# A change to a kernel

A Trainium2 kernel in raw Bass. Each change is traced through the code before it is run; then its result is given, and at the end why.

## The inputs

From the reference program:

~~~python
kernel_name = 'mk_gnn_preln_d2_gnn_r8_868b84'
~~~

The reference program's inputs, by name, type and shape:

~~~text
x: float32 [10000, 64]
src: int32 [160000]
dst: int32 [160000]
edge_attr_64: float32 [160000, 64]
L0_gnn_encW: float32 [64, 64]
L0_gnn_encb: float32 [64]
L0_gnn_eencW: float32 [64, 64]
L0_gnn_eencb: float32 [64]
L0_gnn_convW1: float32 [4, 64, 128]
L0_gnn_convb1: float32 [4, 128]
L0_gnn_convLnG: float32 [4, 128]
L0_gnn_convLnB: float32 [4, 128]
L0_gnn_convW2: float32 [4, 128, 64]
L0_gnn_convb2: float32 [4, 64]
L0_gnn_t: float32 [4]
L0_gnn_normG: float32 [4, 64]
L0_gnn_normB: float32 [4, 64]
L0_gnn_linW: float32 [64, 64]
L0_gnn_linb: float32 [64]
L1_gnn_WQ: float32 [64, 64]
L1_gnn_bQ: float32 [64]
L1_gnn_WK: float32 [64, 64]
L1_gnn_bK: float32 [64]
L1_gnn_WE: float32 [64, 64]
L1_gnn_bE: float32 [64]
L1_gnn_WV: float32 [64, 64]
L1_gnn_bV: float32 [64]
~~~

## The kernel

This version passes the check below. Parts that the changes do not touch are left out, as marked.

~~~python
from contextlib import ExitStack
import concourse.bass as bass
from concourse import mybir
N, E, D = 10000, 160000, 64
L, H = 4, 8
P = 128
EP = E // P
T = 25
NCH = EP // T
NPAIR = NCH // 2
NP = 125
NJ = N // NP
G = 8
NG = NJ // G
NGP = NG // 2
W = T + 1
WM = T + 2
HB = 128
HR = -(-N // HB)
BIG = 1.0e30
EPS, LN_EPS = 1e-7, 1e-5
C = 2
GATH = 16 * T
NGATH = 16 * G
INV_SQRT_HD = (D // H) ** -0.5
F32, I32, BF16 = mybir.dt.float32, mybir.dt.int32, mybir.dt.bfloat16
ALU, ACT, AX = mybir.AluOpType, mybir.ActivationFunctionType, mybir.AxisListType
def gnn_kernel(nc, a, out):
    ctx = ExitStack()
    with ctx:
        def sb(name, shape, dt=F32):
            return ctx.enter_context(nc.sbuf_tensor(name, shape, dt))
        def sem(name):
            return ctx.enter_context(nc.semaphore(name))
        def dram(name, shape, dt=F32):
            return nc.dram_tensor(name, shape, dt, kind="Internal").ap()
        def flat(t):
            return t[:, :, :].rearrange("p a b -> p (a b)")
        def groups(t, c):
            return t.rearrange("p (g c) -> p g c", c=c)
        xtab = dram("xtab", (N, D))
        kvtab = dram("kvtab", (N, 2 * D))
        qtab = dram("qtab", (N, D))
# ... lines 44 to 57 stand in the diff
        linw = sb("linw", [D + 1, D])
        kvqw = sb("kvqw", [D + 1, 3 * D])
        w1 = sb("w1", [D + 1, L * 2 * D])
        w1m = sb("w1m", [D + 1, L])
        w2 = sb("w2", [2 * D, L * D])
        b2 = sb("b2", [NP, L * D])
        w2m = sb("w2m", [2 * D, L])
        b2m = sb("b2m", [NP, L])
# ... lines 66 to 71 left out
        attr = [sb(f"attr{s}", [D + 1, T * P]) for s in range(2)]
        idx = [sb(f"idx{s}", [P, T], I32) for s in range(2)]
        kvg = [sb(f"kvg{s}", [P, T, 2 * D]) for s in range(2)]
        rows = [sb(f"rows{s}", [P, T, 2 * D]) for s in range(2)]
        zbuf = sb("zbuf", [P, D, T])
        mbuf = [sb(f"mbuf{s}", [P, D, T]) for s in range(2)]
        lbuf = sb("lbuf", [P, D, WM])
        flagx = sb("flagx", [P, D, WM])
        smax = sb("smax", [P, D, WM])
        wbuf = sb("wbuf", [P, D, T])
        ebuf = sb("ebuf", [P, D, W])
        fbuf = sb("fbuf", [P, D, W])
        mebuf = sb("mebuf", [P, D, W])
        dscan = sb("dscan", [P, D, W])
        nscan = sb("nscan", [P, D, W])
# ... lines 87 to 103 left out
        headnd = sb("headnd", [P, 2 * D])
        rcar = sb("rcar", [P, D])
        ab = sb("ab", [P, 2, D])
# ... lines 107 to 113 stand in the diff
        kvq = [groups(flat(rows[s])[0:NP, 2 * G * D:5 * G * D], 3 * D) for s in range(2)]
        recd = groups(flat(zbuf)[0:NP, 0:G * D], D)
        h0 = groups(flat(zbuf)[0:NP, G * D:2 * G * D], D)
        h0T = sb("h0T", [D + 1, G * P])
        sqb = groups(flat(mbuf[0])[0:NP, 0:2 * G * D], 2 * D)
        hn = groups(flat(mbuf[1])[0:NP, 0:2 * G * D], 2 * D)
        hrT = flat(wbuf)[:, 0:G * P]
        lnx = groups(flat(dscan)[0:NP, 0:G * D], D)
# ... lines 122 to 124 left out
        PS = ctx.enter_context(nc.psum_tensor("PS", [P, 4096], F32))
        ea = [PS[:, s * 2048:s * 2048 + T * D].rearrange("p (t c) -> p t c", c=D) for s in range(2)]
        psT = PS[0:D, 0:G * P].rearrange("p (g c) -> p g c", c=P)
        psH = PS[0:NP, 1024:2048].rearrange("p (g c) -> p g c", c=2 * D)
        psN = PS[:, 2048:3072].rearrange("p (g c) -> p g c", c=P)
        psX = PS[0:NP, 3072:3072 + G * D].rearrange("p (g c) -> p g c", c=D)
# ... lines 131 to 163 stand in the diff
        x_v = a["x"].rearrange("(p j) c -> p j c", p=NP)
        out_v = out.rearrange("(p j) c -> p j c", p=NP)
        xtab_v = xtab.rearrange("(p j) c -> p j c", p=NP)
        kvtab_v = kvtab.rearrange("(p j) c -> p j c", p=NP)
        qtab_v = qtab.rearrange("(p j) c -> p j c", p=NP)
        nd_v = ndrows[0:E, :].rearrange("(p e) c -> p e c", p=P)
        ms_v = msrows[0:E, :].rearrange("(p e) c -> p e c", p=P)
# ... lines 171 to 181 stand in the diff
        stored = [sem(f"stored{s}") for s in range(2)]
        ea_done, z_done, m_done, l_done, flag_done = (sem(n) for n in "ea_done z_done m_done l_done flag_done".split())
        s_done, w_done, hadd_done, hred_done, hmax_done, cs_done = (
            sem(n) for n in "s_done w_done hadd_done hred_done hmax_done cs_done".split())
        er_done, fr_done, e_done, f_done = (sem(n) for n in "er_done fr_done e_done f_done".split())
        me_done, d_done, n_done, cd_done, cn_done, rows_done = (
            sem(n) for n in "me_done d_done n_done cd_done cn_done rows_done".split())
# ... lines 189 to 195 stand in the diff
        rec_done, agg_done, h0_done, h0T_done, h0c_done, hw1_done, sq_done, ss_done, std_done, rstd_done = (
            sem(n) for n in "rec_done agg_done h0_done h0T_done h0c_done hw1_done sq_done ss_done std_done rstd_done".split())
        hn_done, hnT_done, hr_done, hw2_done, xadd_done = (
            sem(n) for n in "hn_done hnT_done hr_done hw2_done xadd_done".split())
        sq2_done, ss2_done, std2_done, rstd2_done, aff_done, xnew_done = (
            sem(n) for n in "sq2_done ss2_done std2_done rstd2_done aff_done xnew_done".split())
        p_ln, p_std, p_h, p_hT, p_hc, p_x, p_new = (
            sem(n) for n in "p_ln p_std p_h p_hT p_hc p_x p_new".split())
# ... lines 204 to 210 stand in the diff
            sem(n) for n in "q_hT q_hc q_lin q_x1 q_ln q_std q_h q_h2T q_h2c q_kvq q_kc".split())
        qs_in = [sem(f"qs_in{s}") for s in range(2)]
        ms_out = [sem(f"ms_out{s}") for s in range(2)]
        keep_done, qv_done, qsc_done, qc_done, kq_done, sr_done, c1_done, c2_done, ex_done, msg_done, ssc_done, sc_done, ro_done = (
            sem(n) for n in ("keep_done qv_done qsc_done qc_done kq_done sr_done c1_done c2_done ex_done msg_done "
# ... lines 216 to 222 stand in the diff
        LNK = 7
        BRK = 13
        NW = 20
        block = ctx.enter_context(nc.Block())
        held = {e: sem(f"held_{e}") for e in ("sp", "pool", "act", "pe", "dve")}
        def hold(eng, name):
# ... lines 229 to 236 stand in the diff
                (encw[0:D, :], a["encW"]), (encw[D:D + 1, :], a["encb"].unsqueeze(0)),
                (linw[0:D, :], a["linW"]), (linw[D:D + 1, :], a["linb"].unsqueeze(0)),
                (kvqw[0:D, 0:D], a["WK"]), (kvqw[D:D + 1, 0:D], a["bK"].unsqueeze(0)),
                (kvqw[0:D, D:2 * D], a["WV"]), (kvqw[D:D + 1, D:2 * D], a["bV"].unsqueeze(0)),
                (kvqw[0:D, 2 * D:3 * D], a["WQ"]), (kvqw[D:D + 1, 2 * D:3 * D], a["bQ"].unsqueeze(0)),
# ... lines 242 to 247 left out
            assert len(loads) == NW
            for dst, src in loads:
                sp.dma_start(dst, src).then_inc(w_in, 16)
            sp.dma_start(tcol[:, :], a["t"].partition_broadcast(P)).then_inc(w_in, 16)
# ... lines 252 to 287 stand in the diff
                sp.dma_start(xtab_v[:, bass.ds((j * 2 + s) * G, G), :], xnew[s]).then_inc(xnew_out[s], 16)
            with sp.Fori(0, L) as layer:
                with sp.Fori(0, NPAIR) as i:
# ... lines 291 to 318 stand in the diff
                load_x(q, q)
# ... lines 320 to 329 stand in the diff
            with sp.Fori(0, NPAIR) as i:
                for s in range(2):
                    c = sp.snap(i * 2 + s)
                    load_chunk(c, sp.snap(c + L * NCH), sp.snap(i + L * NPAIR), s)
                    sp.wait_ge(qv_done, c + 1)
# ... lines 335 to 354 stand in the diff
        def _(pool):
            pool.sem_inc(q_free, C)
            pool.memset(ident[:, :], 0.0).then_inc(pool_pro, 1)
            pool.memset(tri[:, :], 1.0).then_inc(pool_pro, 1)
            pool.iota(iota_i, pattern=[[1, HB]], base=0, channel_multiplier=0).then_inc(pool_pro, 1)
# ... lines 360 to 367 left out
            with pool.Fori(0, L) as layer:
# ... lines 369 to 382 left out
                pool.indirect_dma_start(headnd[:, :], None, ndrows,
                                        bass.IndirectOffsetOnAxis(ap=hidx[:, :], axis=0)).then_inc(head_in, 16)
                pool.wait_ge(br_dve, layer * BRK + BRK)
                hold(pool, "pool")
                pool.indirect_dma_start(ndrows, bass.IndirectOffsetOnAxis(ap=hidx[:, :], axis=0),
# ... lines 388 to 415 stand in the diff
            pool.indirect_dma_start(qhead[:, :], None, qtab,
                                    bass.IndirectOffsetOnAxis(ap=dsthead[:, :], axis=0)).then_inc(qhead_in, 16)
            with pool.Fori(0, NPAIR) as i:
                for s in range(2):
                    pool.wait_ge(idx_in[s], i * 16 + (16 + 16 * L * NPAIR))
# ... lines 421 to 425 left out
            for s in range(2):
                pool.wait_ge(ms_out[s], 16 * (NPAIR + 1))
            pool.indirect_dma_start(headnd[:, 0:D], None, msrows,
                                    bass.IndirectOffsetOnAxis(ap=hidx[:, :], axis=0)).then_inc(mhead_in, 16)
            pool.wait_ge(b_dve, 3)
# ... lines 431 to 444 stand in the diff
                act.sem_inc(x, C)
# ... lines 446 to 456 stand in the diff
                               start_f[:, bass.ds(c * T + 1, T)].unsqueeze(1).to_broadcast([P, D, T]),
                               ACT.Copy, scale=-BIG).then_inc(flag_done, 1)
                act.wait_ge(m_done, g + 1 + C)
# ... lines 460 to 471 left out
            def store_rows(c, g, u, s):
                act.wait_ge(n_done, g + 1 + C)
                act.wait_ge(stored[s], u * 16 + 16)
                act.activation(rows[s][:, :, 0:D].rearrange("p t c -> p c t"), nscan[:, :, 1:W], ACT.Copy)
                act.activation(rows[s][:, :, D:2 * D].rearrange("p t c -> p c t"), dscan[:, :, 1:W], ACT.Copy).then_inc(rows_done, 1)
                act.wait_ge(rows_done, g + 1 + C)
                act.dma_start(nd_v[:, bass.ds(c * T, T), :], rows[s][:, :, :]).then_inc(stored[s], 16)
            with act.Fori(0, L) as layer:
                g0 = act.snap(layer * NCH)
                u0 = act.snap(layer * NPAIR)
# ... lines 482 to 484 left out
                with act.Fori(0, NPAIR - 1) as i:
                    for s in range(2):
                        c = act.snap(i * 2 + s)
                        g = act.snap(g0 + c)
# ... lines 489 to 496 stand in the diff
                act.wait_ge(br_dve, layer * BRK + 4)
                act.activation(g12[:, :, :], g12[:, :, :], ACT.Exp).then_inc(br_act, 1)
                act.wait_ge(br_dve, layer * BRK + 10)
# ... lines 500 to 508 left out
                def normed():
                    for k in range(G):
                        ins = act.activation(hn[:, k, :], psH[:, k, :], ACT.Copy, scale=rstd[:, k:k + 1])
# ... lines 512 to 584 left out
            with act.Fori(0, NPAIR) as i:
                for s in range(2):
# ... lines 587 to 597 left out
                    act.activation(msout[s].rearrange("p t c -> p c t"), nscan[:, :, 1:W], ACT.Copy).then_inc(ro_done, 1)
                    act.wait_ge(ro_done, c + 1 + C)
                    act.dma_start(ms_v[:, bass.ds(c * T, T), :], msout[s]).then_inc(ms_out[s], 16)
# ... lines 601 to 607 stand in the diff
                    ins = pe.transpose(out[:, k, 0:NP], rows_[:, k, :], ident[0:NP, 0:NP])
                ins.then_inc(last, 1)
            pe.wait_ge(pool_pro, 6)
            pe.wait_ge(w_in, 16 * (NW + 5))
            with pe.Fori(0, NG) as q:
# ... lines 613 to 645 stand in the diff
                pe.transpose(psB, rows[1][:, T - 1, :], ident[:, :]).then_inc(br_pe, 1)
                pe.wait_ge(br_dve, layer * BRK + 6)
                pe.transpose(psA2, rsc[:, 0:P], ident[:, :])
# ... lines 649 to 652 left out
                def times_w1(q):
                    pe.wait_ge(h0c_done, q + 1)
                    for k in range(G):
                        ins = pe.matmul(psH[:, k, :], h0T[:, k * P:k * P + NP], w1[:, bass.ds(layer * (2 * D), 2 * D)], start=True, stop=True)
# ... lines 657 to 660 left out
                def times_w2(q):
# ... lines 662 to 664 left out
                    for k in range(G):
                        ins = pe.matmul(psX[:, k, :], hrT[:, k * P:k * P + NP], w2[:, bass.ds(layer * D, D)], start=True, stop=True)
# ... lines 667 to 687 left out
            def times_lin(q):
# ... lines 689 to 691 left out
                for k in range(G):
                    ins = pe.matmul(psX[:, k, :], h0T[:, k * P:k * P + NP], linw[:, :], start=True, stop=True)
# ... lines 694 to 697 left out
            def times_kvq(q):
# ... lines 699 to 701 left out
                for k in range(G):
                    ins = pe.matmul(psK[:, k, 0:3 * D], hrT[0:D + 1, k * P:k * P + NP], kvqw[:, :], start=True, stop=True)
# ... lines 704 to 725 left out
            pe.wait_ge(ro_done, NCH + C)
            pe.transpose(psA[0:D, :], msout[1][:, T - 1, :], ident[:, :]).then_inc(b_pe, 1)
            pe.wait_ge(b_dve, 1)
            pe.transpose(psB2[:, 0:D], xsc[0:D, 0:P], ident[0:D, 0:D]).then_inc(b_pe, 1)
# ... lines 730 to 736 stand in the diff
                v.sem_inc(o_out[s], 16)
                v.sem_inc(p_out[s], 16)
            chain = sem("dve_chain")
            count = [0, 0]
            def link(ins):
                count[0] += 1
                ins.then_inc(chain, 1)
                v.wait_ge(chain, count[0])
            def signal(ins):
                count[1] += 1
                ins.then_inc(dve_pro, 1)
                v.wait_ge(dve_pro, count[1])
# ... lines 749 to 767 stand in the diff
                v.wait_ge(steps, q * LNK + 1)
                v.tensor_scalar(mu[:, :], mu[:, :], 1.0 / D, None, ALU.mult).then_inc(steps, 1)
                v.wait_ge(steps, q * LNK + 2)
                v.tensor_tensor(lnx, x, mu[:, :].unsqueeze(2).to_broadcast([NP, G, D]), ALU.subtract).then_inc(steps, 1)
                v.wait_ge(steps, q * LNK + 3)
                v.tensor_tensor(lnsq, lnx, lnx, ALU.mult).then_inc(steps, 1)
                v.wait_ge(steps, q * LNK + 4)
                v.tensor_reduce(ss2[:, :], lnsq, AX.X, ALU.add).then_inc(steps, 1)
                v.wait_ge(std_sem, q + 1)
                v.reciprocal(rstd2[:, :], std2[:, :]).then_inc(steps, 1)
                v.wait_ge(steps, q * LNK + 6)
# ... lines 779 to 794 stand in the diff
            link(v.tensor_copy(dst_f, dst_i))
            v.tensor_copy(dsthead[:, :], dst_i[:, 0:1])
            link(v.tensor_copy(col[0], dprev))
            v.tensor_tensor(start_f[:, 1:EP], dst_f[:, 1:EP], dst_f[:, 0:EP - 1], ALU.not_equal)
# ... lines 799 to 807 left out
            v.tensor_copy(hidx[:, :], col[3])
            link(v.tensor_scalar(col[4], col[2], 0.0, None, ALU.is_equal))
            link(v.tensor_tensor(col[5], col[4], cont[:, :], ALU.mult))
            signal(v.tensor_copy(wbc, col[5].to_broadcast([P, P])))
# ... lines 812 to 855 stand in the diff
                v.wait_ge(cs_done, g + C)
                v.tensor_tensor(zbuf[:, :, :], ea[s].rearrange("p t c -> p c t"), xg[s].rearrange("p t c -> p c t"),
                                ALU.add).then_inc(z_done, 1)
# ... lines 859 to 875 left out
            def sums(g, s):
                v.wait_ge(f_done, g + 1 + C)
                v.wait_ge(cn_done, g + C)
                v.tensor_tensor(mebuf[:, :, 1:W], mbuf[s][:, :, :], ebuf[:, :, 1:W], ALU.mult).then_inc(me_done, 1)
                v.wait_ge(rows_done, g + C)
                v.tensor_tensor_scan(flat(dscan), flat(fbuf), flat(ebuf), 0.0, ALU.mult, ALU.add).then_inc(d_done, 1)
                v.wait_ge(me_done, g + 1 + C)
                v.tensor_tensor_scan(flat(nscan), flat(fbuf), flat(mebuf), 0.0, ALU.mult, ALU.add).then_inc(n_done, 1)
                v.wait_ge(d_done, g + 1 + C)
                v.tensor_copy(ebuf[:, :, 0], dscan[:, :, T]).then_inc(cd_done, 1)
                v.wait_ge(n_done, g + 1 + C)
                v.tensor_copy(mebuf[:, :, 0], nscan[:, :, T]).then_inc(cn_done, 1)
            with v.Fori(0, L) as layer:
                g0 = v.snap(layer * NCH)
                u0 = v.snap(layer * NPAIR)
                v.memset(lbuf[:, :, 0:1], -BIG)
                v.memset(ebuf[:, :, 0:1], 0.0)
# ... lines 893 to 900 stand in the diff
                    for s in range(2):
# ... lines 902 to 911 stand in the diff
                def bridge(ins):
                    step[0] += 1
                    ins.then_inc(br_dve, 1)
# ... lines 915 to 1068 left out
def kernel(x, src, dst, edge_attr_64, **w):
# ... lines 1070 to 1073 left out
    ins = {"x": x, "src": src, "dst": dst,
# ... lines 1075 to 1077 left out
        ins[n] = w["L0_gnn_" + n]
    for n in ("WQ", "bQ", "WK", "bK", "WE", "bE", "WV", "bV"):
        ins[n] = w["L1_gnn_" + n]
# ... lines 1081 to 1090 left out
~~~

## The check

Each version is built for the chip and then run in the instruction-level simulator with its race detector on. The run must end, and the outputs must be finite and agree with the reference within bounds. A version can fail by a data race, a semaphore race, a deadlock, NaN or inf, wrong values, a read of memory that it has not written, or a refusal by the build. The simulator fills memory that was never written with NaN and refuses most reads of bytes that still belong to an earlier tile. The race detector takes semaphore waits and drains, with what follows from them, as order. Queue order serves between TensorE's matmuls and transposes, except in the row-tile case below; on another engine it does not order a compute instruction's write after an earlier compute instruction's read, whatever the distance. It also counts as data races, when nothing orders them, two engines on one PSUM bank and 32-partition quadrant, reads included; two matmuls from different row tiles of one tiling mode into one bank and quadrant; and two Pool instructions in which different Q7 cores both read or both write the same 16 partitions, the cores being counted from each operand's start partition. A wait on an engine's compute instruction covers its earlier compute instructions. Most reads of SBUF or PSUM bytes last written under another tensor's name are refused, padding included.

## Change 1, to the kernel above

~~~diff
--- before.py
+++ after.py
@@ -44,14 +44,17 @@
         qstart = dram("qstart", (E, D))
         ndrows = dram("ndrows", (E + 1, 2 * D))
         msrows = dram("msrows", (E + 1, D))
-        endtab = dram("endtab", (NP, NJ), I32)
-        starttab = dram("starttab", (NP, NJ), I32)
         cnttab = dram("cnttab", (HR, HB))
         ident = sb("ident", [P, P])
         tri = sb("tri", [P, P])
         start_f = sb("start_f", [P, EP + 1])
         headneg = sb("headneg", [P, EP])
-        x_res = sb("x_res", [NP, NJ * D])
+        x_all = sb("x_all", [P, NJ * D])
+        x_res = x_all[0:NP, :]
+        endix = sb("endix", [NP, NJ], I32)
+        startix = sb("startix", [NP, NJ], I32)
+        counts = sb("counts", [HR, HB])
+        zeros = sb("zeros", [P, T * D // 4])
         eew = sb("eew", [D + 1, D])
         wew = sb("wew", [D + 1, D])
         encw = sb("encw", [D + 1, D])
@@ -107,7 +110,6 @@
         fixed = sb("fixed", [P, 2 * D])
         qhead = sb("qhead", [P, D])
         dsthead = sb("dsthead", [P, 1], I32)
-        nidx = [sb(f"nidx{s}", [NP, G], I32) for s in range(2)]
         nd = [kvg[s][0:NP, 0:G, :] for s in range(2)]
         xold = [groups(flat(rows[s])[0:NP, 0:G * D], D) for s in range(2)]
         xnew = [groups(flat(rows[s])[0:NP, G * D:2 * G * D], D) for s in range(2)]
@@ -131,33 +133,27 @@
         psK = PS[0:NP, 1024:1024 + G * 256].rearrange("p (g c) -> p g c", c=256)
         psA, psB = PS[:, 3712:3840], PS[:, 3840:3968]
         psA2, psB2 = PS[:, 1664:1792], PS[:, 1792:1920]
-        psHist = PS[0:HR, 3584:3584 + HB]
-        psOff = PS[0:NP, 3712:3713]
-        dst_i = flat(kvg[0])[:, 0:EP].bitcast(I32)
-        dst_f = flat(kvg[0])[:, EP:2 * EP]
-        ne_f = flat(kvg[1])[:, 0:EP]
-        tmp_i = flat(kvg[1])[:, EP:2 * EP].bitcast(I32)
-        hi_b = flat(rows[0])[:, 2560:2560 + EP // 2].bitcast(BF16)
-        lo_b = flat(rows[1])[:, 2560:2560 + EP // 2].bitcast(BF16)
+        psHist, psOff = PS[0:HR, 1664:1792], PS[0:NP, 1792:1793]
+        dst_i = flat(wbuf)[:, 0:EP].bitcast(I32)
+        dst_f = flat(mbuf[0])[:, 0:EP]
+        ne_f = flat(mbuf[1])[:, 0:EP]
+        tmp_i = flat(nscan)[:, 0:EP].bitcast(I32)
         iota_i = flat(smax)[:, 0:HB].bitcast(I32)
-        iota_b = flat(smax)[:, HB:HB + HB // 2].bitcast(BF16)
-        zero_b = flat(smax)[:, 2 * HB:2 * HB + HB // 2].bitcast(BF16)
-        pcol_i = flat(smax)[:, 3 * HB:3 * HB + 1].bitcast(I32)
-        col = [flat(smax)[:, 3 * HB + 1 + n:3 * HB + 2 + n] for n in range(8)]
-        dprev = flat(smax)[:, 3 * HB + 16:3 * HB + 17].bitcast(I32)
-        wbc = flat(smax)[:, 4 * HB:5 * HB]
-        oh_lo = [flat(b)[:, 0:T * HB // 2].bitcast(BF16).rearrange("p (t c) -> p t c", c=HB) for b in (ebuf, fbuf)]
-        oh_hi = [flat(b)[:, 0:T * HR // 2 + 1].bitcast(BF16)[:, 0:T * HR].rearrange("p (t c) -> p t c", c=HR)
-                 for b in (nscan, lbuf)]
-        cntbuf = flat(dscan)[0:HR, 0:HB]
-        cnt = flat(smax)[0:NP, 5 * HB:5 * HB + NJ]
-        cum = flat(smax)[0:NP, 6 * HB:6 * HB + NJ]
-        has = flat(smax)[0:NP, 7 * HB:7 * HB + NJ]
-        epos = flat(smax)[0:NP, 8 * HB:8 * HB + NJ]
-        epos_i = flat(smax)[0:NP, 9 * HB:9 * HB + NJ].bitcast(I32)
-        spos = flat(smax)[0:NP, 10 * HB:10 * HB + NJ]
-        spos_i = flat(smax)[0:NP, 11 * HB:11 * HB + NJ].bitcast(I32)
-        nrow = flat(smax)[0:1, 12 * HB:12 * HB + 2 * D]
+        pcol_i = flat(smax)[:, HB:HB + 1].bitcast(I32)
+        dprev = flat(smax)[:, HB + 1:HB + 2].bitcast(I32)
+        col = [flat(smax)[:, HB + 2 + n:HB + 3 + n] for n in range(6)]
+        wbc = flat(smax)[:, 2 * HB:3 * HB]
+        nrow = flat(smax)[0:1, 3 * HB:3 * HB + 2 * D]
+        used = [0]
+        def part(floats):
+            used[0] += floats
+            return x_all[:, used[0] - floats:used[0]]
+        oh_lo = part(T * HB // 2).bitcast(BF16).rearrange("p (t c) -> p t c", c=HB)
+        oh_hi = part(-(-T * HR // 2)).bitcast(BF16)[:, 0:T * HR].rearrange("p (t c) -> p t c", c=HR)
+        hi_b, lo_b = part(EP // 2).bitcast(BF16), part(EP // 2).bitcast(BF16)
+        iota_b = part(HB // 2).bitcast(BF16)
+        cnt, cum, has, epos, spos = (part(NJ)[0:NP, :] for n in range(5))
+        off = part(1)[0:NP, :]
         attrT = a["attrT"].rearrange("k (c m) -> k c m", c=NCH)
         src_v = a["src"].rearrange("(p e) -> p e", p=P)
         dst_v = a["dst"].rearrange("(p e) -> p e", p=P)
@@ -171,11 +167,12 @@
         qst_v = qstart.rearrange("(p e) c -> p (e c)", p=P)
         qst_t = qstart.rearrange("(p e) c -> p e c", p=P)
         cnt_v = cnttab.rearrange("a b -> (a b)")[0:N].rearrange("(p j) -> p j", p=NP)
-        x3 = x_res[:, :].rearrange("p (j c) -> p j c", c=D)
+        x3 = x_res.rearrange("p (j c) -> p j c", c=D)
         w_in, x_in, dst_in = sem("w_in"), sem("x_in"), sem("dst_in")
-        pool_pro, dve_pro, act_pro = sem("pool_pro"), sem("dve_pro"), sem("act_pro")
-        qzero, const_out, cnt_out, cnt_in, tab_out = (sem(n) for n in "qzero const_out cnt_out cnt_in tab_out".split())
-        dp_in, zero_done, onehots, hist, passT, offs = (sem(n) for n in "dp_in zero_done onehots hist passT offs".split())
+        pool_pro, dve_pro = sem("pool_pro"), sem("dve_pro")
+        qzero, const_out, cnt_out, cnt_in = (sem(n) for n in "qzero const_out cnt_out cnt_in".split())
+        dp_in, onehots, hist, counted, tables, passT, offs = (
+            sem(n) for n in "dp_in onehots hist counted tables passT offs".split())
         attr_in = [sem(f"attr_in{s}") for s in range(2)]
         idx_in = [sem(f"idx_in{s}") for s in range(2)]
         gathered = [sem(f"gathered{s}") for s in range(2)]
@@ -189,7 +186,6 @@
         reset_done, bias_done = sem("reset_done"), sem("bias_done")
         tail_done, br_pe, br_dve, br_act = (sem(n) for n in "tail_done br_pe br_dve br_act".split())
         head_in, head_out = sem("head_in"), sem("head_out")
-        nidx_in = [sem(f"nidx_in{s}") for s in range(2)]
         nd_in = [sem(f"nd_in{s}") for s in range(2)]
         xold_in = [sem(f"xold_in{s}") for s in range(2)]
         xnew_out = [sem(f"xnew_out{s}") for s in range(2)]
@@ -204,7 +200,6 @@
         p_out = [sem(f"p_out{s}") for s in range(2)]
         q_in = [sem(f"q_in{s}") for s in range(2)]
         q_free = sem("q_free")
-        q_idx = [sem(f"q_idx{s}") for s in range(2)]
         q_out = [sem(f"q_out{s}") for s in range(2)]
         q_sc = [sem(f"q_sc{s}") for s in range(2)]
         q_hT, q_hc, q_lin, q_x1, q_ln, q_std, q_h, q_h2T, q_h2c, q_kvq, q_kc = (
@@ -216,7 +211,6 @@
                              "ssc_done sc_done ro_done").split())
         qhead_in, a_reset = sem("qhead_in"), sem("a_reset")
         b_pe, b_dve, mhead_in, mhead_out = (sem(n) for n in "b_pe b_dve mhead_in mhead_out".split())
-        o_idx = [sem(f"o_idx{s}") for s in range(2)]
         o_in = [sem(f"o_in{s}") for s in range(2)]
         o_out = [sem(f"o_out{s}") for s in range(2)]
         o_done = sem("o_done")
@@ -229,8 +223,7 @@
             eng.sem_inc(held[name], 1)
         @block.sync
         def _(sp):
-            sp.dma_start(dst_i, dst_v).then_inc(dst_in, 16)
-            sp.dma_start(x_res[:, :], x_v.rearrange("p j c -> p (j c)")).then_inc(x_in, 16)
+            sp.dma_start(x_res, x_v.rearrange("p j c -> p (j c)")).then_inc(x_in, 16)
             loads = [
                 (eew[0:D, :], a["eencW"]), (eew[D:D + 1, :], a["eencb"].unsqueeze(0)),
                 (wew[0:D, :], a["WE"]), (wew[D:D + 1, :], a["bE"].unsqueeze(0)),
@@ -252,36 +245,25 @@
             for dst, src in ((ng, a["normG"]), (nb, a["normB"])):
                 sp.dma_start(dst[:, 0:(L - 1) * D], src[1:L, :].rearrange("l c -> (l c)").partition_broadcast(NP)).then_inc(w_in, 16)
                 sp.dma_start(dst[:, (L - 1) * D:], src[0, :].partition_broadcast(NP)).then_inc(w_in, 16)
+            sp.dma_start(dst_i, dst_v).then_inc(dst_in, 16)
             sp.wait_ge(dve_pro, 1)
             sp.dma_start(dprev[1:P, :], dst_v[0:P - 1, EP - 1:EP], allow_slow_non_contiguous=True).then_inc(dp_in, 16)
             sp.wait_ge(dve_pro, 2)
             sp.dma_start(ndrows[E:E + 1, :], nrow).then_inc(const_out, 16)
             sp.dma_start(msrows[E:E + 1, :], nrow[:, 0:D]).then_inc(const_out, 16)
+            with sp.Fori(0, NGP) as i:
+                for s in range(2):
+                    q = sp.snap(i * 2 + s)
+                    sp.wait_ge(p_new, q + 1 + C)
+                    sp.dma_start(xtab_v[:, bass.ds(q * G, G), :], xnew[s]).then_inc(p_out[s], 16)
             sp.wait_ge(dve_pro, 3)
-            with sp.Fori(0, NCH) as c:
-                sp.dma_start(qst_v[:, bass.ds(c * T * D, T * D)], flat(mebuf)[:, 0:T * D]).then_inc(qzero, 16)
-            with sp.Fori(0, NGP) as i:
-                for s in range(2):
-                    q = sp.snap(i * 2 + s)
-                    sp.wait_ge(p_new, q + 1)
-                    sp.dma_start(xtab_v[:, bass.ds(q * G, G), :], xnew[s]).then_inc(p_out[s], 16)
-            sp.wait_ge(dve_pro, 5)
-            sp.dma_start(cnttab, cntbuf).then_inc(cnt_out, 16)
-            sp.wait_ge(cnt_out, 16)
-            sp.dma_start(cnt, cnt_v).then_inc(cnt_in, 16)
-            sp.wait_ge(dve_pro, 7)
-            sp.dma_start(endtab, epos_i).then_inc(tab_out, 16)
-            sp.dma_start(starttab, spos_i).then_inc(tab_out, 16)
-            sp.wait_ge(tab_out, 32)
             def load_chunk(c, g, u, s):
                 sp.wait_ge(ea_done, g + 1)
                 sp.dma_start(attr[s][0:D, :], attrT[:, c, :]).then_inc(attr_in[s], 16)
                 sp.wait_ge(z_done, g + 1)
                 sp.dma_start(idx[s][:, :], src_v[:, bass.ds(c * T, T)]).then_inc(idx_in[s], 16)
             def load_group(layer, j, s):
-                u = sp.snap(layer * NGP + j)
-                sp.wait_ge(h0_done, u * 2 + s + 1)
-                sp.dma_start(nidx[s][:, :], endtab[:, bass.ds((j * 2 + s) * G, G)]).then_inc(nidx_in[s], 16)
+                sp.wait_ge(h0_done, layer * NG + (j * 2 + s + 1))
                 sp.dma_start(xold[s], xtab_v[:, bass.ds((j * 2 + s) * G, G), :]).then_inc(xold_in[s], 16)
             def store_group(layer, j, s):
                 sp.wait_ge(xnew_done, layer * NG + j * 2 + s + 1)
@@ -291,28 +273,29 @@
                     for s in range(2):
                         c = sp.snap(i * 2 + s)
                         load_chunk(c, sp.snap(layer * NCH + c), sp.snap(layer * NPAIR + i), s)
+                        with sp.If(layer < 1):
+                            sp.dma_start(qst_v[:, bass.ds(c * (T * D), T * D)].rearrange("p (n f) -> p n f", n=4),
+                                         zeros[:, :].unsqueeze(1).to_broadcast([P, 4, T * D // 4])).then_inc(qzero, 16)
+                with sp.If(layer < 1):
+                    sp.wait_ge(counted, NCH + C)
+                    sp.dma_start(cnttab, counts[:, :]).then_inc(cnt_out, 16)
+                    sp.wait_ge(cnt_out, 16)
+                    sp.dma_start(cnt, cnt_v).then_inc(cnt_in, 16)
                 for s in range(2):
                     sp.wait_ge(stored[s], layer * (16 * NPAIR) + 16 * (NPAIR + 1))
-                for j in range(3):
+                for j in range(4):
                     load_group(layer, j // 2, j % 2)
-                load_group(layer, 1, 1)
-                store_group(layer, 0, 0)
                 with sp.Fori(2, NGP) as j:
-                    load_group(layer, j, 0)
-                    store_group(layer, j - 2, 1)
-                    load_group(layer, j, 1)
-                    store_group(layer, j - 1, 0)
-                for j in range(NG - 3, NG):
+                    for s in range(2):
+                        load_group(layer, j, s)
+                        store_group(layer, j - 2, s)
+                for j in range(NG - 4, NG):
                     store_group(layer, j // 2, j % 2)
             def load_x(q, s):
                 sp.wait_ge(q_x1, q + 1)
                 hold(sp, "sp")
                 sp.dma_start(xold[s], xtab_v[:, bass.ds(q * G, G), :]).then_inc(q_in[s], 16)
                 sp.dma_start(xnew[s], x_v[:, bass.ds(q * G, G), :]).then_inc(q_in[s], 16)
-            def load_starts(q, s):
-                sp.wait_ge(q_free, q + 1)
-                hold(sp, "sp")
-                sp.dma_start(nidx[s][:, :], starttab[:, bass.ds(q * G, G)]).then_inc(q_idx[s], 16)
             for s in range(2):
                 sp.wait_ge(xnew_out[s], 16 * (L * NGP + 1))
             for q in range(2):
@@ -320,10 +303,7 @@
             with sp.Fori(0, NGP - 1) as i:
                 for s in range(2):
                     q = sp.snap(i * 2 + s)
-                    load_starts(q, s)
                     load_x(q + 2, s)
-            for q in (NG - 2, NG - 1):
-                load_starts(q, q % 2)
             for s in range(2):
                 sp.wait_ge(q_sc[s], NGP * NGATH)
                 sp.wait_ge(q_out[s], NGP * 32 + 32)
@@ -335,20 +315,10 @@
                     sp.dma_start(qs[s], qst_t[:, bass.ds(c * T, T), :]).then_inc(qs_in[s], 16)
             for s in range(2):
                 sp.wait_ge(ms_out[s], 16 * (NPAIR + 1))
-            def load_out(j, s):
-                sp.wait_ge(o_done, j * 2 + s + 1)
-                sp.dma_start(nidx[s][:, :], endtab[:, bass.ds((j * 2 + s) * G, G)]).then_inc(o_idx[s], 16)
-            def store_out(j, s):
-                sp.wait_ge(o_done, j * 2 + s + 1 + C)
-                sp.dma_start(out_v[:, bass.ds((j * 2 + s) * G, G), :], xnew[s]).then_inc(o_out[s], 16)
-            for s in range(2):
-                load_out(0, s)
-            with sp.Fori(0, NGP - 1) as j:
-                for s in range(2):
-                    store_out(j, s)
-                    load_out(j + 1, s)
-            for s in range(2):
-                store_out(NGP - 1, s)
+            with sp.Fori(0, NGP) as j:
+                for s in range(2):
+                    sp.wait_ge(o_done, j * 2 + s + 1 + C)
+                    sp.dma_start(out_v[:, bass.ds((j * 2 + s) * G, G), :], xnew[s]).then_inc(o_out[s], 16)
             for s in range(2):
                 sp.wait_ge(o_out[s], 16 * (NGP + 1))
         @block.gpsimd
@@ -388,28 +358,23 @@
                                         fixed[:, :], None).then_inc(head_out, 16)
                 pool.wait_ge(head_out, layer * 16 + 16)
                 hold(pool, "pool")
-                with pool.Fori(0, NGP) as j:
-                    for s in range(2):
-                        u = pool.snap(layer * NGP + j)
-                        pool.wait_ge(nidx_in[s], (u + 1) * 16)
-                        pool.wait_ge(h0_done, u * 2 + s + 1)
-                        hold(pool, "pool")
-                        for k in range(G):
-                            pool.indirect_dma_start(nd[s][:, k, :], None, ndrows,
-                                                    bass.IndirectOffsetOnAxis(ap=nidx[s][:, k:k + 1], axis=0)).then_inc(nd_in[s], 16)
+                for j in range(NG):
+                    pool.wait_ge(h0_done, layer * NG + (j + 1))
+                    hold(pool, "pool")
+                    for k in range(G):
+                        pool.indirect_dma_start(nd[j % 2][:, k, :], None, ndrows,
+                                                bass.IndirectOffsetOnAxis(ap=endix[:, j * G + k:j * G + k + 1], axis=0)).then_inc(nd_in[j % 2], 16)
                 for s in range(2):
                     pool.wait_ge(xnew_out[s], layer * (16 * NGP) + 16 * (NGP + 1))
             pool.wait_ge(qzero, 16 * NCH)
-            with pool.Fori(0, NGP) as i:
-                for s in range(2):
-                    pool.wait_ge(q_idx[s], i * 16 + 16)
-                    pool.wait_ge(q_kc, i * 2 + s + 1 + C)
-                    hold(pool, "pool")
-                    for k in range(G):
-                        pool.indirect_dma_start(qstart, bass.IndirectOffsetOnAxis(ap=nidx[s][:, k:k + 1], axis=0),
-                                                kvq[s][:, k, 2 * D:3 * D], None,
-                                                bounds_check=E - 1, oob_is_err=False).then_inc(q_sc[s], 16)
-                    pool.wait_ge(q_sc[s], i * NGATH + NGATH)
+            for j in range(NG):
+                pool.wait_ge(q_kc, j + 1 + C)
+                for k in range(G):
+                    pool.indirect_dma_start(qstart, bass.IndirectOffsetOnAxis(ap=startix[:, j * G + k:j * G + k + 1], axis=0),
+                                            kvq[j % 2][:, k, 2 * D:3 * D], None,
+                                            bounds_check=E - 1, oob_is_err=False).then_inc(q_sc[j % 2], 16)
+                if j:
+                    pool.wait_ge(q_sc[(j - 1) % 2], ((j - 1) // 2 + 1) * NGATH)
                     pool.sem_inc(q_free, 1)
             for s in range(2):
                 pool.wait_ge(q_out[s], NGP * 32 + 32)
@@ -431,14 +396,11 @@
             pool.indirect_dma_start(msrows, bass.IndirectOffsetOnAxis(ap=hidx[:, :], axis=0),
                                     fixed[:, 0:D], None).then_inc(mhead_out, 16)
             pool.wait_ge(mhead_out, 16)
-            with pool.Fori(0, NGP) as j:
-                for s in range(2):
-                    pool.wait_ge(o_idx[s], j * 16 + 16)
-                    pool.wait_ge(o_done, j * 2 + s + 1)
-                    hold(pool, "pool")
-                    for k in range(G):
-                        pool.indirect_dma_start(nd[s][:, k, 0:D], None, msrows,
-                                                bass.IndirectOffsetOnAxis(ap=nidx[s][:, k:k + 1], axis=0)).then_inc(o_in[s], 16)
+            for j in range(NG):
+                pool.wait_ge(o_done, j + 1)
+                for k in range(G):
+                    pool.indirect_dma_start(nd[j % 2][:, k, 0:D], None, msrows,
+                                            bass.IndirectOffsetOnAxis(ap=endix[:, j * G + k:j * G + k + 1], axis=0)).then_inc(o_in[j % 2], 16)
         @block.scalar
         def _(act):
             for x in (l_done, flag_done, er_done, fr_done, e_done, f_done, rows_done, qv_done, q_kc, ro_done):
@@ -446,11 +408,25 @@
             for s in range(2):
                 act.sem_inc(stored[s], 16)
                 act.sem_inc(ms_out[s], 16)
-            with act.Fori(0, NG) as q:
+            act.sem_inc(p_new, C)
+            def root(q):
                 act.wait_ge(p_ln, q * LNK + 5)
                 act.activation(std2[:, :], ss2[:, :], ACT.Sqrt, bias=epscol[0:NP, :], scale=1.0 / D).then_inc(p_std, 1)
-                act.wait_ge(p_hT, q + 1)
+            def encoded(q, u, s, following):
+                act.wait_ge(p_hT, q + 1 + C)
                 act.activation(h0T[0:D, :].rearrange("p (g c) -> p g c", c=P)[:, :, 0:NP], psT[:, :, 0:NP], ACT.Copy).then_inc(p_hc, 1)
+                if following:
+                    root(q + 1)
+                act.wait_ge(p_x, q + 1)
+                act.wait_ge(p_out[s], u * 16 + 16)
+                hold(act, "act")
+                act.activation(xnew[s], psX, ACT.Copy).then_inc(p_new, 1)
+            root(0)
+            with act.Fori(0, NGP - 1) as i:
+                for s in range(2):
+                    encoded(act.snap(i * 2 + s), i, s, True)
+            for s in range(2):
+                encoded(NG - 2 + s, NGP - 1, s, s == 0)
             def flags_and_logits(c, g, s, layer):
                 act.wait_ge(s_done, g + C)
                 act.activation(flagx[:, :, 1:T + 1],
@@ -489,8 +465,8 @@
                         flags_and_logits(c + 1, g + 1, 1 - s, layer)
                         store_rows(c, g, u0 + i, s)
                         exponentials(g + 1)
+                store_rows(NCH - 2, g0 + (NCH - 2), u0 + (NPAIR - 1), 0)
                 flags_and_logits(NCH - 1, g0 + (NCH - 1), 1, layer)
-                store_rows(NCH - 2, g0 + (NCH - 2), u0 + (NPAIR - 1), 0)
                 exponentials(g0 + (NCH - 1))
                 store_rows(NCH - 1, g0 + (NCH - 1), u0 + (NPAIR - 1), 1)
                 act.activation(tailr[:, :, :], smax[:, :, T].unsqueeze(1).to_broadcast([P, 2, D]), ACT.Copy).then_inc(tail_done, 1)
@@ -601,7 +577,7 @@
         @block.tensor
         def _(pe):
             pe.sem_inc(ea_done, C)
-            pe.sem_inc(hist, C)
+            pe.sem_inc(p_hT, C)
             def transposes(out, rows_, last):
                 hold(pe, "pe")
                 for k in range(G):
@@ -613,33 +589,36 @@
                 pe.wait_ge(p_h, q + 1)
                 transposes(psT, h0, p_hT)
                 pe.wait_ge(p_hc, q + 1)
+                pe.wait_ge(p_new, q + C)
+                hold(pe, "pe")
                 for k in range(G):
                     ins = pe.matmul(psX[:, k, :], h0T[:, k * P:k * P + NP], encw[:, :], start=True, stop=True)
                 ins.then_inc(p_x, 1)
             pe.wait_ge(dve_pro, 4)
             pe.matmul(psA, wbc, ident[:, :], start=True, stop=True).then_inc(passT, 1)
-            pe.wait_ge(zero_done, 1)
-            pe.matmul(psHist, zero_b[:, 0:HR], zero_b, start=True, stop=False)
-            with pe.Fori(0, NPAIR) as i:
-                for s in range(2):
-                    pe.wait_ge(onehots, i * 2 + s + 1 + C)
-                    for k in range(T):
-                        ins = pe.matmul(psHist, oh_hi[s][:, k, :], oh_lo[s][:, k, :], start=False, stop=False)
-                    ins.then_inc(hist, 1)
-            pe.matmul(psHist, zero_b[:, 0:HR], zero_b, start=False, stop=True).then_inc(hist, 1)
-            pe.wait_ge(dve_pro, 6)
-            pe.matmul(psOff, tri[0:NP, 0:NP], cum[:, NJ - 1:NJ], start=True, stop=True).then_inc(offs, 1)
             def edge_terms(g, u, s, weight):
                 pe.wait_ge(attr_in[s], u * 16 + 16)
                 pe.wait_ge(z_done, g + 1)
                 for k in range(T):
                     ins = pe.matmul(ea[s][:, k, :], attr[s][:, k * P:(k + 1) * P], weight[:, :], start=True, stop=True)
                 ins.then_inc(ea_done, 1)
-            pe.wait_ge(dve_pro, 8)
             with pe.Fori(0, L) as layer:
                 with pe.Fori(0, NPAIR) as i:
                     for s in range(2):
-                        edge_terms(pe.snap(layer * NCH + i * 2 + s), pe.snap(layer * NPAIR + i), s, eew)
+                        c = pe.snap(i * 2 + s)
+                        with pe.If(layer < 1):
+                            pe.wait_ge(counted, c + C)
+                            hold(pe, "pe")
+                        edge_terms(pe.snap(layer * NCH + c), pe.snap(layer * NPAIR + i), s, eew)
+                        with pe.If(layer < 1):
+                            pe.wait_ge(onehots, c + 1)
+                            hold(pe, "pe")
+                            for k in range(T):
+                                ins = pe.matmul(psHist, oh_hi[:, k, :], oh_lo[:, k, :], start=k == 0, stop=k == T - 1)
+                            ins.then_inc(hist, 1)
+                with pe.If(layer < 1):
+                    pe.wait_ge(tables, 1)
+                    pe.matmul(psOff, tri[0:NP, 0:NP], cum[:, NJ - 1:NJ], start=True, stop=True).then_inc(offs, 1)
                 pe.wait_ge(tail_done, layer + 1)
                 pe.wait_ge(cn_done, layer * NCH + NCH + C)
                 pe.transpose(psA, tailr[:, :, :].rearrange("p a c -> p (a c)"), ident[:, :])
@@ -730,7 +709,7 @@
         @block.vector
         def _(v):
             for x in (z_done, m_done, s_done, w_done, cs_done, me_done, d_done, n_done, cd_done, cn_done,
-                      h0_done, xadd_done, q_x1, onehots, msg_done, qsc_done, ssc_done, o_done):
+                      h0_done, xadd_done, q_x1, counted, msg_done, qsc_done, ssc_done, o_done):
                 v.sem_inc(x, C)
             for s in range(2):
                 v.sem_inc(xnew_out[s], 16)
@@ -749,19 +728,10 @@
             signal(v.memset(dprev, -1))
             v.memset(nrow[:, 0:D], 0.0)
             signal(v.memset(nrow[:, D:2 * D], 1.0))
-            signal(v.memset(mebuf[:, :, :], 0.0))
-            for s in range(2):
-                v.memset(attr[s][D:D + 1, :], 1.0)
-            v.memset(h0T[:, :], 1.0)
+            v.memset(h0T[D:D + 1, :], 1.0)
             v.memset(rsc[:, 0:1], -BIG)
             v.memset(xsc[:, 0:1], 0.0)
             link(v.memset(epscol[:, :], LN_EPS))
-            v.wait_ge(w_in, 16 * (NW + 5))
-            for weight, mean, k, n in ((w1, w1m, D + 1, 2 * D), (w2, w2m, 2 * D, D), (b2, b2m, NP, D)):
-                wv = weight[:, :].rearrange("k (l n) -> k l n", l=L)
-                link(v.tensor_reduce(mean[:, :], wv, AX.X, ALU.add))
-                link(v.tensor_scalar(mean[:, :], mean[:, :], 1.0 / n, None, ALU.mult))
-                link(v.tensor_tensor(wv, wv, mean[:, :].unsqueeze(2).to_broadcast([k, L, n]), ALU.subtract))
             def layer_norm(x, q, steps, std_sem):
                 hold(v, "dve")
                 v.tensor_reduce(mu[:, :], x, AX.X, ALU.add).then_inc(steps, 1)
@@ -779,16 +749,15 @@
                 v.tensor_tensor(lnx, lnx, rstd2[:, :].unsqueeze(2).to_broadcast([NP, G, D]), ALU.mult).then_inc(steps, 1)
                 v.wait_ge(steps, q * LNK + 7)
             v.wait_ge(x_in, 16)
-            with v.Fori(0, NGP) as i:
-                for s in range(2):
-                    q = v.snap(i * 2 + s)
-                    layer_norm(x3[:, bass.ds(q * G, G), :], q, p_ln, p_std)
-                    v.tensor_scalar(h0, lnx, 0.0, None, ALU.max).then_inc(p_h, 1)
-                    v.wait_ge(p_x, q + 1)
-                    v.wait_ge(p_out[s], i * 16 + 16)
-                    v.tensor_copy(xnew[s], psX).then_inc(p_new, 1)
-                    v.wait_ge(p_new, q + 1)
-            link(v.memset(x_res[:, :], 0.0))
+            with v.Fori(0, NG) as q:
+                layer_norm(x3[:, bass.ds(q * G, G), :], q, p_ln, p_std)
+                v.wait_ge(p_hT, q + C)
+                v.tensor_scalar(h0, lnx, 0.0, None, ALU.max).then_inc(p_h, 1)
+                v.wait_ge(p_h, q + 1)
+            for s in range(2):
+                v.memset(attr[s][D:D + 1, :], 1.0)
+            v.memset(counts[:, :], 0.0)
+            signal(v.memset(zeros[:, :], 0.0))
             v.wait_ge(dst_in, 16)
             v.wait_ge(dp_in, 16)
             v.wait_ge(pool_pro, 6)
@@ -812,44 +781,56 @@
             v.wait_ge(passT, 1)
             link(v.tensor_copy(passkeep[:, :], psA))
             link(v.tensor_scalar(passneg[:, :], passkeep[:, :], -1.0, BIG, ALU.add, ALU.mult))
-            v.memset(zero_b, 0.0).then_inc(zero_done, 1)
             v.tensor_copy(iota_b, iota_i)
             link(v.tensor_scalar(tmp_i, dst_i, 7, None, ALU.logical_shift_right))
             link(v.tensor_copy(hi_b, tmp_i))
             link(v.tensor_scalar(tmp_i, dst_i, HB - 1, None, ALU.bitwise_and))
             link(v.tensor_copy(lo_b, tmp_i))
-            with v.Fori(0, NPAIR) as i:
-                for s in range(2):
-                    c = v.snap(i * 2 + s)
-                    v.wait_ge(hist, c + 1)
-                    v.tensor_tensor(oh_hi[s], hi_b[:, bass.ds(c * T, T)].unsqueeze(2).to_broadcast([P, T, HR]),
-                                    iota_b[:, 0:HR].unsqueeze(1).to_broadcast([P, T, HR]), ALU.is_equal)
-                    v.tensor_tensor(oh_lo[s], lo_b[:, bass.ds(c * T, T)].unsqueeze(2).to_broadcast([P, T, HB]),
-                                    iota_b.unsqueeze(1).to_broadcast([P, T, HB]), ALU.is_equal).then_inc(onehots, 1)
-            v.wait_ge(hist, NCH + 1 + C)
-            signal(v.tensor_copy(cntbuf, psHist))
-            v.wait_ge(cnt_in, 16)
-            link(v.tensor_tensor_scan(cum, cnt, cnt, 0.0, ALU.add, ALU.max))
-            signal(v.tensor_scalar(has, cnt, 0.0, None, ALU.is_gt))
-            v.wait_ge(offs, 1)
-            link(v.tensor_copy(col[6][0:NP, :], psOff))
-            link(v.tensor_scalar(cum, cum, col[6][0:NP, :], None, ALU.add))
-            link(v.tensor_tensor(spos, cum, cnt, ALU.subtract))
-            for pos, before in ((epos, 1.0), (spos, 0.0)):
-                link(v.tensor_scalar(pos, cum if before else spos, -before - E, None, ALU.add))
-                link(v.tensor_tensor(pos, pos, has, ALU.mult))
-                link(v.tensor_scalar(pos, pos, float(E), None, ALU.add))
-            link(v.tensor_copy(epos_i, epos))
-            signal(v.tensor_copy(spos_i, spos))
+            def one_hots(c):
+                v.tensor_tensor(oh_hi, hi_b[:, bass.ds(c * T, T)].unsqueeze(2).to_broadcast([P, T, HR]),
+                                iota_b[:, 0:HR].unsqueeze(1).to_broadcast([P, T, HR]), ALU.is_equal)
+                v.tensor_tensor(oh_lo, lo_b[:, bass.ds(c * T, T)].unsqueeze(2).to_broadcast([P, T, HB]),
+                                iota_b.unsqueeze(1).to_broadcast([P, T, HB]), ALU.is_equal).then_inc(onehots, 1)
+            def add_counts(c):
+                v.wait_ge(counted, c + C)
+                v.wait_ge(hist, c + 1)
+                v.tensor_tensor(counts[:, :], counts[:, :], psHist, ALU.add).then_inc(counted, 1)
+            for c in range(2):
+                one_hots(c)
+                add_counts(c)
+            v.wait_ge(w_in, 16 * (NW + 5))
+            for weight, mean, k, n in ((w1, w1m, D + 1, 2 * D), (w2, w2m, 2 * D, D), (b2, b2m, NP, D)):
+                wv = weight[:, :].rearrange("k (l n) -> k l n", l=L)
+                link(v.tensor_reduce(mean[:, :], wv, AX.X, ALU.add))
+                link(v.tensor_scalar(mean[:, :], mean[:, :], 1.0 / n, None, ALU.mult))
+                link(v.tensor_tensor(wv, wv, mean[:, :].unsqueeze(2).to_broadcast([k, L, n]), ALU.subtract))
             v.wait_ge(const_out, 32)
-            v.wait_ge(tab_out, 32)
-            v.wait_ge(qzero, 16 * NCH)
             for s in range(2):
                 v.wait_ge(p_out[s], 16 * (NGP + 1))
             v.memset(lbuf[:, :, T + 1:WM], -BIG)
             v.memset(flagx[:, :, 0:1], 0.0)
             v.memset(flagx[:, :, T + 1:WM], -BIG)
-            signal(v.memset(fbuf[:, :, 0:1], 0.0))
+            link(v.memset(fbuf[:, :, 0:1], 0.0))
+            def node_tables():
+                steps = [0]
+                def table(ins):
+                    steps[0] += 1
+                    ins.then_inc(tables, 1)
+                    v.wait_ge(tables, steps[0])
+                v.wait_ge(cnt_in, 16)
+                table(v.tensor_tensor_scan(cum, cnt, cnt, 0.0, ALU.add, ALU.max))
+                v.tensor_scalar(has, cnt, 0.0, None, ALU.is_gt)
+                v.wait_ge(offs, 1)
+                table(v.tensor_copy(off, psOff))
+                table(v.tensor_scalar(cum, cum, off, None, ALU.add))
+                table(v.tensor_tensor(spos, cum, cnt, ALU.subtract))
+                for pos, before in ((epos, 1.0), (spos, 0.0)):
+                    table(v.tensor_scalar(pos, cum if before else spos, -before - E, None, ALU.add))
+                    table(v.tensor_tensor(pos, pos, has, ALU.mult))
+                    table(v.tensor_scalar(pos, pos, float(E), None, ALU.add))
+                v.tensor_copy(endix[:, :], epos)
+                table(v.tensor_copy(startix[:, :], spos))
+                table(v.memset(x_res, 0.0))
             def message(c, g, u, s):
                 v.wait_ge(gathered[s], u * GATH + GATH)
                 v.wait_ge(ea_done, g + 1 + C)
@@ -893,8 +874,6 @@
                 v.memset(mebuf[:, :, 0:1], 0.0)
                 v.memset(headr[:, :], -BIG).then_inc(reset_done, 1)
                 v.wait_ge(reset_done, layer + 1)
-                v.tensor_tensor(x3, x3, b2[:, bass.ds(layer * D, D)].unsqueeze(1).to_broadcast([NP, NJ, D]), ALU.add).then_inc(bias_done, 1)
-                v.wait_ge(bias_done, layer + 1)
                 message(0, g0, u0, 0)
                 maximum(0, g0, 0)
                 with v.Fori(0, NPAIR - 1) as i:
@@ -902,10 +881,17 @@
                         c = v.snap(i * 2 + s)
                         g = v.snap(g0 + c)
                         message(c + 1, g + 1, u0 + i + s, 1 - s)
+                        with v.If(layer < 1):
+                            one_hots(c + 2)
                         sums(g, s)
                         maximum(c + 1, g + 1, 1 - s)
+                        with v.If(layer < 1):
+                            add_counts(c + 2)
+                with v.If(layer < 1):
+                    node_tables()
+                v.tensor_tensor(x3, x3, b2[:, bass.ds(layer * D, D)].unsqueeze(1).to_broadcast([NP, NJ, D]), ALU.add).then_inc(bias_done, 1)
+                sums(g0 + (NCH - 2), 0)
                 message(NCH - 1, g0 + (NCH - 1), u0 + (NPAIR - 1), 1)
-                sums(g0 + (NCH - 2), 0)
                 maximum(NCH - 1, g0 + (NCH - 1), 1)
                 sums(g0 + (NCH - 1), 1)
                 step = [0]
~~~

### Trace

1. Hunks in order.
 - Buffers: endtab, starttab and nidx go. x_all [128, 5120 floats], endix, startix, counts and zeros come.
 - Views: dst_i moves to wbuf, dst_f/ne_f to mbuf, tmp_i to nscan. One-hots and node tables become parts of x_all. psHist/psOff move to PSUM columns 1664 and 1792.
 - Semaphores: counted and tables are new; zero_done, tab_out and the index ones go.
 - SP: dst load later; encoder stores before dve_pro 3; qstart zeroing and cnttab inside layer 0; node group loop reordered; index loads gone.
 - Pool: static loops indexed by endix/startix.
 - ACT: encoder PSUM copy and a root one group ahead; tail order changed.
 - PE: p_hT preset, p_new wait, histogram per chunk inside layer 0.
 - DVE: relu ahead, counting interleaved, tables late, bias moved, tail reordered.

2. Sizes: NCH=50, NPAIR=25, NJ=80, NG=10, NGP=5, HR=79. `part` takes 1600+988+625+625+64+5*80+1 = 4303 floats, below 5120. `-(-T * HR // 2)` is 988, which holds the 1975 bf16 values. SBUF growth is 320+320+512+1600 bytes less two small nidx, about 2.7 KB; the full total cannot be formed because declarations are left out.

3. Encoder. p_hT starts at C=2 from PE, p_new at 2 from ACT. q=0: DVE relu waits p_hT>=2, met. PE transposes after p_h>=1; ACT waits p_hT>=3, copies psT, then does root(1). Does root(1) block? It needs p_ln>=12, and DVE reaches its fifth step of q=1 without waiting for ACT. ACT then waits p_x>=1 and p_out[0]>=16 (preset) and copies psX. q=1: PE's matmul waits p_new>=3, the first copy. q=9: root is skipped (`s == 0`). h0 of q+1 is written after `v.wait_ge(p_hT, q + C)`, so the transposes of q have read it. h0T is rewritten only after ACT's own p_x wait. No cycle, no overlap.

4. Now h0T is memset only in row D. The matmul reads `h0T[:, k * P:k * P + NP]` over 65 rows; rows 0..63 of exactly those columns are written by the `[:, :, 0:NP]` activation. Padding columns are unread. mebuf loses its full memset, but column 0 is set per layer and `mebuf[:, :, 1:W]` is written in sums before its scan.

5. Counting, first trips. onehots, hist and tables start at 0, counted at 2. DVE one_hots(0) gives onehots 1; add_counts(0) waits hist>=1. PE c=0: counted>=2 met, edge_terms(0) needs attr_in[0]>=16 and z_done>=1 (preset 2). SP issues that attr load once dve_pro 3 is signalled, before DVE reaches counting. Hist(0) runs, counted becomes 3. PE c=1 waits counted>=3, hist 2, counted 4.
 Middle, DVE c=10: message(11), one_hots(12), sums(10), maximum(11), add_counts(12) waits hist>=13. PE c=12: counted>=14 after add_counts(11), z_done>=13 after message(10), onehots>=13. Then message(12) at c=11 needs ea_done>=15, which edge_terms(12) meets.
 Last: c=47 does one_hots(49) and add_counts(49), counted 52, the exact SP wait `NCH + C`. The numbers close.

6. PSUM. ea[0] is columns 0..1599, banks 0..3; psHist sits in bank 3 too. Does DVE read ea[0] while PE writes psHist? hist(c+2) waits onehots, which one_hots(c+2) raises after message(c+1); the next message follows add_counts(c+2), which waited hist. Does PE write ea[0] while DVE reads psHist? `pe.wait_ge(counted, c + C)` precedes each edge_terms of layer 0. The 25 hist matmuls are contiguous on PE, so their own group survives.

7. ea[1] is columns 2048..3647, banks 4..7, overlapping psX (bank 6) and psA (bank 7). ACT's last psX copy against edge_terms(1): PE itself has no p_new>=12 wait. But PE waits attr_in[1], whose DMA SP issues after its loop waited `p_new, q + 1 + C` = 12. Ordered by transitivity. The psA read for passkeep is linked before one_hots(0), and edge_terms(1) waits counted>=3. Both close.

8. x_all lifetime. x3's layer-norm reads are waited step by step before one-hots overwrite them. oh_hi is rewritten only after hist of the former chunk. cnt arrives by DMA with cnt_in awaited. PE's psOff waits tables>=1 for cum, and DVE waits offs before changing cum. psOff's bank 3 has no DVE reader then: message(48) is earlier and message(49) reads ea[1]. `table(v.memset(x_res, 0.0))` follows waits covering every read, hist>=50 included. The bias add follows that wait.

9. The bias lost its own wait. Is a later x3 reader ordered? sums and maximum wait on later DVE instructions, and a wait covers earlier ones; d_done in sums does this.

10. endix in Pool: `pool.wait_ge(h0_done, layer * NG + (j + 1))` is met at once for j=0,1 by the preset. Could the gather read unwritten endix? `pool.wait_ge(br_dve, layer * BRK + BRK)` comes first, and DVE's bridge follows node_tables. startix is later still. nd slot j%2 waits for h0 of group j-2, so slot reuse is safe.

11. Tail and stores. DVE sums(48), message(49), maximum(49), sums(49) against ACT store_rows(48), flags(49), exponentials(49): sums(48) needs f_done of 48, already made in the loop; each wait points backwards. SP: load group 4 needs h0 of group 2, then store 0; xnew of group 2 needs store 0 and comes after its own h0. Group 5 needs h0(3), then store 1, same shape. The exact node pipeline is left out, but no printed line makes a cycle.

12. q scatter: scatter j is issued, then j-1 awaited, then q_free rises. The semaphores alternate by parity, so each q_sc wait has one set of increments that can meet it. q_free still means group q-2 is finished. After the loop q_sc is awaited by SP in full. qzero reaches 16*50 from 50 DMAs; a zero-step source may repeat, as the Trainium skill's DMA page says.

13. dve_pro now ends at 4, and printed waits ask for at most 4. Pool's wait for xtab in layer 0 lies in left-out lines. SP's own order stops at p_new; DVE awaits p_out before message(0). Operands: add_counts has one PSUM input; two SBUF inputs start at partition 0.

14. Weighing: no printed line gives a fault. The riskiest new access is psHist sharing bank 3 with ea[0]; `pe.wait_ge(counted, c + C)` together with the onehots wait closes it. Residual risk is Pool's unseen layer 0 waits and the runtime conditionals. The forecast is a pass.

Verdict before the run: it passes the check (chance of passing: 77 in 100).

### Result

The version passed the check.

## Why change 1 passed

A near version failed with a data race:

~~~text
PsumBankConflict: PSUM bank conflict (core 0): PE WRITE(PS) and the earlier DVE READ(PS) both use PSUM bank 3, partitions 0-31, and nothing orders them: the earlier instruction is DVE instruction #118 and engine PE is only synchronized with DVE instructions through #117.
Prior Instruction I-3005 : DVE TensorTensor wait:S[hist]>=1 out=[dt.float32@counts_set:[[128, 79], [1, 128]]] in=[dt.float32@counts_set:[[128, 79], [1, 128]], dt.float32@PS_set+1664:[[4096, 79], [1, 128]]] op=AluOpType.add  update:S[counted]++1
[cut]
~~~

From that version to this one:

~~~diff
--- before.py
+++ after.py
@@ -606,13 +606,15 @@
                 with pe.Fori(0, NPAIR) as i:
                     for s in range(2):
+                        c = pe.snap(i * 2 + s)
                         with pe.If(layer < 1):
-                            c = pe.snap(i * 2 + s)
+                            pe.wait_ge(counted, c + C)
+                            hold(pe, "pe")
+                        edge_terms(pe.snap(layer * NCH + c), pe.snap(layer * NPAIR + i), s, eew)
+                        with pe.If(layer < 1):
                             pe.wait_ge(onehots, c + 1)
-                            pe.wait_ge(counted, c + C)
                             hold(pe, "pe")
                             for k in range(T):
                                 ins = pe.matmul(psHist, oh_hi[:, k, :], oh_lo[:, k, :], start=k == 0, stop=k == T - 1)
                             ins.then_inc(hist, 1)
-                        edge_terms(pe.snap(layer * NCH + i * 2 + s), pe.snap(layer * NPAIR + i), s, eew)
                 with pe.If(layer < 1):
                     pe.wait_ge(tables, 1)
@@ -791,7 +793,7 @@
                                 iota_b.unsqueeze(1).to_broadcast([P, T, HB]), ALU.is_equal).then_inc(onehots, 1)
             def add_counts(c):
+                v.wait_ge(counted, c + C)
                 v.wait_ge(hist, c + 1)
                 v.tensor_tensor(counts[:, :], counts[:, :], psHist, ALU.add).then_inc(counted, 1)
-                v.wait_ge(counted, c + 1 + C)
             for c in range(2):
                 one_hots(c)
~~~

The weakest place is PSUM bank 3. `ea[0]` covers columns 0 to 1599, so its last 64 columns lie in the bank that starts at column 1536, and `psHist` at 1664 is in the same bank. The check counts any two engines in one bank and quadrant as a conflict unless ordered, and the Trainium skill's PSUM page calls such a collision a hardware error even at disjoint columns.

The near version ran the histogram of chunk c first and `edge_terms` of the same chunk after it. Its `counted, c + C` wait stood before the histogram, so it covered `add_counts(c - 1)` only: at c = 0 the preset 2 met it, and `edge_terms(0)` did not wait for `add_counts(0)`. The message shows that read, I-3005, waiting `hist` >= 1 and unordered with a PE write; by the code the write is `edge_terms(0)` into `ea[0]`, the only PE write to bank 3 between the histogram of chunk 0 and the wait for `counted` 3.

This version puts `edge_terms` first, behind `pe.wait_ge(counted, c + C)`, which needs `add_counts(c - 1)` finished. `add_counts(c)` waits `hist` c + 1, so it starts after both PE groups. Conversely, hist(c) waits `onehots`, raised from c = 2 on after `message(c - 1)`, and `message(c)` follows `add_counts(c)` (chunks 0 and 1 are counted before any message), so DVE reads no `ea[0]` during the histogram.

The trace in hindsight. The forecast was right. Step 6 decided it: it asked both directions of the bank 3 sharing and closed them with the `counted` and `onehots` waits; the near version had no `counted` wait between the histogram and `edge_terms`. Recounted against the code: 4303 floats, counted 14 and 52, z_done 13, ea_done 15, root(1) at p_ln 12. The node pipeline in steps 10 and 11, the consumer of `q_free` in step 12 and Pool's wait for `xtab` in step 13 rested on left-out lines; the pass settles those doubts for the simulator only. Behaviour on a chip was not run.

To carry over. When a new PSUM accumulator shares a bank with a tensor that another loop step writes, check that the reader of each is finished before the other's next write, chunk by chunk, and test the first trip, where a preset semaphore can meet the wait with nothing done.
